# A change to a kernel

A Trainium2 kernel in raw Bass. Each change is traced through the code before it is run; then its result is given, and at the end why.

## The inputs

From the reference program:

~~~python
kernel_name = 'mk_seq_postln_d1_jaxref_r8_d150b4'
~~~

The reference program's inputs, by name, type and shape:

~~~text
L0_attn_x: float32 [16, 512, 128]
L0_attn_gamma: float32 [128]
L0_attn_w_q: float32 [128, 128]
L0_attn_w_kv: float32 [128, 256]
L0_attn_w_out: float32 [128, 128]
L0_ffn_w1_w: float32 [512, 128]
L0_ffn_w1_s: float32 [512]
L0_ffn_w2_w: float32 [512, 128]
L0_ffn_w2_s: float32 [512]
L0_ffn_h1_w: float32 [512, 512]
L0_ffn_h1_s: float32 [512]
L0_ffn_h2_w: float32 [512, 512]
L0_ffn_h2_s: float32 [512]
L0_ffn_w3_w: float32 [128, 512]
L0_ffn_w3_s: float32 [128]
~~~

## The kernel

This version passes the check below. Parts that the changes do not touch are left out, as marked.

~~~python
from contextlib import ExitStack
import concourse.bass as bass
from concourse import mybir
F32 = mybir.dt.float32
F32R = mybir.dt.float32r
ALU = mybir.AluOpType
ACT = mybir.ActivationFunctionType
AX = mybir.AxisListType
P = 128
H, DH = 8, 16
MAIN, PROD8, ONE, LIN = 128, 128, 136, 137
FEAT, DUP, HEAD = 153, 153, 160
SIG, DEN = 16, 17
VS = DH + 1
KV = P + H * VS
REST = FEAT - MAIN
LN_EPS, DEN_EPS, NORM_EPS = 1e-5, 1e-5, 1e-12
FRONT, MIDDLE, FFN, TAIL = range(4)
RING = (
    ("stateT", MIDDLE, 0), ("restT", MIDDLE, 1), ("xT", FRONT, 2), ("acc0", MIDDLE, 0), ("acc1", MIDDLE, 1),
    ("kv0", FRONT, 3), ("kv1", FRONT, 2), ("kv2", FRONT, 3), ("kv3", FRONT, 2), ("qT", FRONT, 0), ("out", MIDDLE, 1),
    ("sq0", FRONT, 2), ("sq1", FRONT, 1), ("rest0", FRONT, 3), ("sq2", FRONT, 0), ("sq3", FRONT, 2), ("sq4", FRONT, 1),
    ("rest1", FRONT, 3), ("sq5", FRONT, 0), ("sq6", FRONT, 2), ("state", FRONT, 1), ("sq7", FRONT, 3))
FPS = (
    ("a0", FFN, 0), ("b0", FFN, 1), ("a1", FFN, 2), ("b1", FFN, 3), ("a2", FFN, 0), ("b2", FFN, 1), ("a3", FFN, 2),
    ("b3", FFN, 3), ("yT", TAIL, 0), ("two0", FFN, 1), ("two1", FFN, 2), ("two2", FFN, 3), ("two3", FFN, 0),
    ("three0", FFN, 1), ("three1", FFN, 3), ("three2", FFN, 2), ("x1T", MIDDLE, 0), ("three3", FFN, 1), ("y", FFN, 3))
FIRST_ONLY = {"xT": 2}
ELSEWHERE = {(1, "kv2"), (1, "kv3"), (1, "qT")}
def is_positive(count):
    return not isinstance(count, int) or count > 0
def bank_of(table, what):
    return next(b for w, _, b in table if w == what)
def writes_before(table, batches, t, what, bank=None):
    if not isinstance(t, int):
        full = max([stage for _, stage, _ in table] + [FIRST_ONLY.get(w, 0) for w, _, _ in table])
        per_step = sum(bank in (None, b) and w not in FIRST_ONLY for w, _, b in table)
        return per_step * (t - full) + writes_before(table, batches, full, what, bank)
    at = [w for w, _, _ in table].index(what)
    return sum(bank in (None, b) and (step < t or n < at) and 0 <= step - stage < FIRST_ONLY.get(w, batches)
               and (step, w) not in ELSEWHERE
               for step in range(t + 1) for n, (w, stage, b) in enumerate(table))
def build(nc, x, xT, w_q, w_kv, w_out, w1t, w2t, h1t, h2t, w3t, scales, consts, sel_d, rn_rows, out):
    B, N, D = x.shape
    HID = w1t.shape[1]
    NT = N // P
    KT = HID // P
    assert D == P and H * DH == P and NT == 4 and KT == 4 and B % 2 == 0
    x_d = x.rearrange("b (p j) d -> b p j d", j=NT)
    x_res_d = x.rearrange("b (j p) d -> b p j d", j=NT)
# ... lines 51 to 53 left out
    with ExitStack() as ctx:
        def sb(name, shape, dt=F32):
            return ctx.enter_context(nc.sbuf_tensor(name, shape, dt))
        def sem(name):
            return ctx.enter_context(nc.semaphore(name))
        ring = ctx.enter_context(nc.psum_tensor("ring", [P, 4, 512], F32))
        fps = ctx.enter_context(nc.psum_tensor("fps", [P, 4, 512], F32))
        w_qkv_raw = sb("w_qkv_raw", [P, 3 * P])
        w_qkv = sb("w_qkv", [P, KV + P])
        w_qkv_hi = sb("w_qkv_hi", [P, KV + P], F32R)
        w_qkv_lo = sb("w_qkv_lo", [P, KV + P], F32R)
# ... lines 65 to 71 left out
        sel_raw = sb("sel_raw", [P, 5 * P])
        sel = sb("sel", [P, 5 * P], F32R)
# ... lines 74 to 80 left out
        WN = oh2 + KT * HID
        LOADS = (2, 1, 1, 1)
        w_parts = ((0, o3), (o3, oh1), (oh1, oh2), (oh2, WN))
        to_act = oh1 + 5 * N // 2
        CHECKS = ((0, o3, 0), (o3, oh1, 1), (oh1, to_act, 2), (to_act, oh2, 2), (oh2, WN, 3))
        w_hi = sb("w_hi", [P, WN], F32R)
        w_raw = sb("w_raw", [P, WN])
        x_nrm = sb("x_nrm", [P, NT, D])
# ... lines 89 to 92 left out
        rn = sb("rn", [P, NT])
        rn_row = sb("rn_row", [P, N])
        x_cols = sb("x_cols", [P, N])
        x_scaled = sb("x_scaled", [P, N])
        xn = sb("xn", [P, NT, D])
        xnT_hi = sb("xnT_hi", [P, N], F32R)
        xnT_lo = sb("xnT_lo", [P, N], F32R)
        v_one = sb("v_one", [P, NT, H, 2 * DH])
        phi_k = sb("phi_k", [P, NT, H, HEAD])
        k_half = sb("k_half", [P, 2, H])
        k_mid = sb("k_mid", [P, 2, H, DH])
        qT = [sb(f"qT{g}", [P, N], F32R) for g in range(2)]
# ... lines 105 to 122 left out
        x1T = [sb(f"x1T_{n}", [P, N], F32R) for n in ("hi", "lo")]
# ... lines 124 to 135 left out
        consts_loaded, scales_loaded, sel_loaded = sem("consts_loaded"), sem("scales_loaded"), sem("sel_loaded")
        sel_ready = sem("sel_ready")
        qkv_w_loaded, w_out_loaded = sem("qkv_w_loaded"), sem("w_out_loaded")
        ffn_w_loaded = [sem(f"ffn_w_loaded{n}") for n in range(4)]
        nrm_loaded, x1_nrm_loaded, res_loaded = sem("nrm_loaded"), sem("x1_nrm_loaded"), sem("res_loaded")
        cols_loaded, rn_stored, rn_row_loaded = sem("cols_loaded"), sem("rn_stored"), sem("rn_row_loaded")
        x_scaled_ready, x_lo_ready = sem("x_scaled_ready"), sem("x_lo_ready")
        stored = sem("stored")
        consts_set = sem("consts_set")
        qkv_w_ready = sem("qkv_w_ready")
        w_hi_ready = [sem(f"w_hi_ready{part}") for part in range(4)]
        front_full, front_free, q_front_ready = sem("front_full"), sem("front_free"), sem("q_front_ready")
        first_lo_ready, lo_sums_ready, lo_sums_added, lo_sum_ready = (
            sem(n) for n in ("first_lo_ready", "lo_sums_ready", "lo_sums_added", "lo_sum_ready"))
        sq_ready, ss_ready, ssc_ready, rn_ready, xn_ready = (
            sem(n) for n in ("sq_ready", "ss_ready", "ssc_ready", "rn_ready", "xn_ready"))
        x_hi_ready, q_hi_ready, q_lo_ready = sem("x_hi_ready"), sem("q_hi_ready"), sem("q_lo_ready")
        ring_full = sem("ring_full")
        ring_free = [sem(f"ring_free{b}") for b in range(4)]
        phi_k_ready, k_half_ready, k_mid_ready, k_small_ready = (
            sem(n) for n in ("phi_k_ready", "k_half_ready", "k_mid_ready", "k_small_ready"))
# ... lines 157 to 174 left out
        HALVES = (slice(0, N // 2), slice(N // 2, N))
        THREE_BANK, Y_BANK, YT_BANK = (1, 0), (3, 2), (1, 0)
        def peeled(step, t):
            step(t, t % 2, *(0 <= t - stage < B for stage in range(4)))
        def steps_from_2(eng, step):
            peeled(step, 2)
            with eng.Fori(0, B // 2 - 2) as r:
                for half in range(2):
                    step(2 * r + 3 + half, (1 + half) % 2, True, True, True, True)
            for t in range(B - 1, B + 3):
                peeled(step, t)
        def written(table, t, what):
            return writes_before(table, B, t, what) + 1
        def read(table, t, what):
            return writes_before(table, B, t, what, bank_of(table, what)) + 1
        def is_step(t, n):
            return isinstance(t, int) and t == n
        def x_tiles(t, tile):
            return tile[:, :] if t == 1 else tile[:, :].rearrange("c (p j) -> c j p", j=NT)
        def ring_tiles(t):
            bank = ring[:, bank_of(RING, "xT"), :]
            return bank if t == 1 else bank.rearrange("c (j p) -> c j p", j=NT)
        FRONT_BANK = {"kv2": 1, "kv3": 2, "qT": 3}
        def front_bank(t, what):
            return fps[:, FRONT_BANK[what], :] if is_step(t, 1) and what in FRONT_BANK else ring[:, bank_of(RING, what), :]
        def wait_kv(eng, t, j):
            if is_step(t, 1) and j >= 2:
                eng.wait_ge(front_free, j - 1)
            else:
                eng.wait_ge(ring_free[bank_of(RING, f"kv{j}")], read(RING, t, f"kv{j}"))
        W_CHUNKS = [(b - a) // N for a, b in w_parts]
        def weight_chunks(eng, part, chunks):
            eng.wait_ge(ffn_w_loaded[part], 16 * LOADS[part])
            for n in chunks:
                c = w_parts[part][0] + n * N
                yield w_hi[:, c:c + N], w_raw[:, c:c + N]
        def low_bits(a, b):
            return w_raw[:, a:b].bitcast(mybir.dt.uint16).rearrange("p (n two) -> p n two", two=2)[:, :, 0]
        def products(eng, j):
            base = phi_k[:, j, :, LIN:LIN + DH]
            part, (hs, hn), (es, en) = base.ap[0], base.ap[1], base.ap[2]
            fixed = bass.AP(base.tensor, base.offset, [part, [hs, hn], [0, 7], [es, en]])
            moved = bass.AP(base.tensor, base.offset + es, [part, [hs, hn], [1, 7], [es, en]])
            out = phi_k[:, j, :, DH:MAIN].rearrange("p h (s e) -> p h s e", e=DH)
            return eng.tensor_tensor(out, fixed, moved, ALU.mult)
        @block.sync
        def _(sp):
            sp.dma_start(x_nrm[:, :, :], x_d[0]).then_inc(nrm_loaded, 16)
            sp.dma_start(w_qkv_raw[:, 0:2 * P], w_kv).then_inc(qkv_w_loaded, 16)
            sp.dma_start(w_qkv_raw[:, 2 * P:], w_q).then_inc(qkv_w_loaded, 16)
            def load_ffn_weights(part, *weights):
                for o, w in weights:
                    k, n = w.shape[0] // P, w.shape[1]
                    sp.dma_start(w_raw[:, o:o + k * n].rearrange("p (k n) -> p k n", k=k),
                                 w.rearrange("(k p) n -> p k n", p=P)).then_inc(ffn_w_loaded[part], 16)
            def load_norm_parts(n):
                sp.wait_ge(sq_ready, n)
                sp.dma_start(x_nrm[:, :, :], x_d[bass.ds(n, 1)].rearrange("b p j d -> (b p) j d"))\
                    .then_inc(nrm_loaded, 16)
            def load_cols(n):
                if is_positive(n - 2):
                    sp.wait_ge(x_scaled_ready, n - 2)
                sp.dma_start(x_cols[:, :], xT[bass.ds(n, 1)].rearrange("b d n -> (b d) n")).then_inc(cols_loaded, 16)
            def spread_norms(n):
                sp.wait_ge(rn_ready, n + 1)
                sp.dma_start(rn_d, rn[:, :]).then_inc(rn_stored, 16)
                sp.wait_ge(rn_stored, 16 * (n - 1))
                sp.dma_start(rn_row[:, :], rn_all).then_inc(rn_row_loaded, 16)
            def load_residual(n):
                if is_positive(n):
                    sp.wait_ge(ring_free[bank_of(RING, "out")], read(RING, n, "out"))
                sp.dma_start(x_res[:, :, :], x_res_d[bass.ds(n, 1)].rearrange("b p j d -> (b p) j d"))\
                    .then_inc(res_loaded, 16)
            def step(t, par, front, middle, ffn, tail):
                if front and not is_step(t, B - 1):
                    if not is_step(t, 1):
                        load_norm_parts(t + 1)
                    load_cols(t + 1)
                    if not is_step(t, 1):
                        spread_norms(t + 1)
                if front:
                    load_residual(t)
                if is_step(t, 1):
                    spread_norms(2)
                if is_step(t, B + 2):
                    for half in range(2):
                        js = slice(2 * half, 2 * half + 2)
                        sp.wait_ge(z_scaled, half + 1)
                        sp.dma_start(out_d[B - 1][:, js, :], o_b[:, js, :]).then_inc(stored, 16)
                elif tail:
                    sp.wait_ge(out_ready, t - 2)
                    sp.dma_start(out_d[bass.ds(t - 3, 1)].rearrange("b p j d -> (b p) j d"), o_b[:, :, :])\
                        .then_inc(stored, 16)
            load_ffn_weights(0, (o1, w1t), (o2, w2t))
            load_ffn_weights(1, (o3, w3t))
            sp.dma_start(sel_raw[:, :], sel_d).then_inc(sel_loaded, 16)
            sp.dma_start(o_b[:, :, :], x_res_d[1]).then_inc(x1_nrm_loaded, 16)
            load_ffn_weights(2, (oh1, h1t))
            load_ffn_weights(3, (oh2, h2t))
            load_residual(0)
            sp.dma_start(w_o[:, :], w_out).then_inc(w_out_loaded, 16)
            sp.wait_ge(xn_ready, 1)
            sp.dma_start(x_nrm[:, :, :], x_d[2]).then_inc(nrm_loaded, 16)
            peeled(step, 1)
            steps_from_2(sp, step)
            sp.wait_ge(stored, 16 * (B + 1))
        @block.tensor
        def _(pe):
            def bank_wait(table, free, t, what):
                before = read(table, t, what) - 1
                if is_positive(before):
                    pe.wait_ge(free[bank_of(table, what)], before)
            def transpose_x(t):
                pe.wait_ge(xn_ready, t + 1)
                bank_wait(RING, ring_free, t, "xT")
                for j in range(NT):
                    mm = nc.tensor.transpose(ring[:, bank_of(RING, "xT"), j * P:(j + 1) * P], xn[:, j, :], ident)
                mm.then_inc(ring_full, 1)
                if is_step(t, 0):
                    keep_busy(256)
                    keep_busy(256)
            def project_kv(t, j):
                if j == 0 and not is_step(t, 0) and not is_step(t, 1):
                    pe.wait_ge(x_lo_ready, t - 1)
                elif j == 0:
                    pe.wait_ge(ring_free[bank_of(RING, "xT")], read(RING, t, "xT"))
                    if is_step(t, 0):
                        pe.wait_ge(qkv_w_ready, 7)
                if not (is_step(t, 1) and j >= 2):
                    bank_wait(RING, ring_free, t, f"kv{j}")
                for n, (x_part, w_part) in enumerate(((xnT_hi, w_qkv_hi), (xnT_hi, w_qkv_lo), (xnT_lo, w_qkv_hi))):
                    mm = nc.tensor.matmul(front_bank(t, f"kv{j}")[:, 0:KV], x_part[:, j * P:(j + 1) * P],
                                          w_part[:, 0:KV], start=(n == 0), stop=(n == 2))
                mm.then_inc(front_full if is_step(t, 1) and j >= 2 else ring_full, 1)
            def project_q(t):
                if not is_step(t, 1):
                    bank_wait(RING, ring_free, t, "qT")
                for n, (x_part, w_part) in enumerate(((xnT_hi, w_qkv_hi), (xnT_hi, w_qkv_lo), (xnT_lo, w_qkv_hi))):
                    mm = nc.tensor.matmul(front_bank(t, "qT"), w_part[:, KV:], x_part[:, :],
                                          start=(n == 0), stop=(n == 2))
                mm.then_inc(front_full if is_step(t, 1) else ring_full, 1)
            def wait_q_lo(t, g):
                if g == 0:
                    pe.wait_ge(q_lo_ready, t + 1)
                elif is_step(t, 1):
                    pe.wait_ge(q_front_ready, 1)
                else:
                    pe.wait_ge(ring_free[bank_of(RING, "qT")], read(RING, t, "qT"))
            def sums_of_q(t, f):
                g, l = f // 4, f % 4
                if f == 0 and is_step(t, 0):
                    pe.wait_ge(sel_ready, 1)
                if l == 0:
                    wait_q_lo(t, g)
                bank_wait(RING, ring_free, t, f"sq{f}")
                nc.tensor.matmul(ring[:, bank_of(RING, f"sq{f}"), :], sel[:, l * P:(l + 1) * P], qT[g][:, :],
                                 start=True, stop=True).then_inc(ring_full, 1)
                if is_step(t, 0) and 2 <= f < 7 or is_step(t, 1) and 2 <= f < 5:
                    keep_busy(P)
            def rest_of_q(t, g):
                wait_q_lo(t, g)
                bank_wait(RING, ring_free, t, f"rest{g}")
                nc.tensor.matmul(ring[:, bank_of(RING, f"rest{g}"), :], sel[:, 4 * P:5 * P], qT[g][:, :],
                                 start=True, stop=True).then_inc(ring_full, 1)
            def state(t, tiles=range(NT)):
                bank = bank_of(RING, "state")
                for j in tiles:
                    if j == 0:
                        bank_wait(RING, ring_free, t, "state")
                    pe.wait_ge(phi_k_ready, NT * t + j + 1)
                    pe.wait_ge(k_small_ready, 2 * t + j // 2 + 1)
# ... lines 346 to 351 left out
                if NT - 1 in tiles:
                    mm.then_inc(ring_full, 1)
            def transpose_state(t):
                pe.wait_ge(ring_free[bank_of(RING, "state")], read(RING, t - 1, "state"))
                bank_wait(RING, ring_free, t, "stateT")
                for g in range(2):
                    mm = nc.tensor.transpose(ring[:, bank_of(RING, "stateT"), g * P:(g + 1) * P],
                                             st[:, g, 0:MAIN], ident)
                mm.then_inc(ring_full, 1)
            def transpose_rest(t):
                pe.wait_ge(st_rest_ready, t)
                bank_wait(RING, ring_free, t, "restT")
                nc.tensor.transpose(ring[:, bank_of(RING, "restT"), 0:P],
                                    st_rest[:, :, :, :].rearrange("p g j f -> p (g j f)"), ident).then_inc(ring_full, 1)
            def apply_main(t):
                pe.wait_ge(ring_free[bank_of(RING, "stateT")], read(RING, t, "stateT"))
                for g in range(2):
                    bank_wait(RING, ring_free, t, f"acc{g}")
                for g in range(2):
                    for hh in range(4):
                        f = 4 * (hh // 2) + 2 * g + hh % 2
                        if (g, hh) == (1, 3):
                            pe.wait_ge(ring_free[bank_of(RING, "restT")], read(RING, t, "restT"))
                        nc.tensor.matmul(ring[32 * hh:32 * hh + 32, bank_of(RING, f"acc{g}"), :],
                                         w_main[:, g * P + 32 * hh:g * P + 32 * hh + 32], phiT[:, f, :],
# ... lines 377 to 385 left out
            def project_out(t):
                pe.wait_ge(att_ready, t)
                bank_wait(RING, ring_free, t, "out")
                for j in range(NT):
                    mm = nc.tensor.matmul(ring[:, bank_of(RING, "out"), j * P:(j + 1) * P],
                                          att[:, j * P:(j + 1) * P], w_o[:, :], start=True, stop=True)
                mm.then_inc(ring_full, 1)
            def transpose_x1(t, par):
                pe.wait_ge(x1_ready, t)
                bank_wait(FPS, f_free, t, "x1T")
                for j in range(NT):
                    mm = nc.tensor.transpose(fps[:, bank_of(FPS, "x1T"), j * P:(j + 1) * P], x1[par][:, j, :], ident)
                mm.then_inc(f_full, 1)
# ... lines 399 to 407 left out
            def layer1(t, m, in_full):
                for what, o in ((f"a{m}", o1), (f"b{m}", o2)):
                    bank_wait(FPS, f_free, t, what)
                    if what == "a0":
                        pe.wait_ge(f_free[bank_of(FPS, "x1T")], read(FPS, t - 1, "x1T"))
                    product(bank_of(FPS, what), o + m * P, x1T[0][:, :], x1T[1][:, :], True, True, in_full)\
                        .then_inc(f_full, 1)
# ... lines 415 to 429 left out
            def layer2(t, m, tiles, in_full):
                hidden(t, f"two{m}", oh1, HID, 0, None, m, tiles, in_full)
            def layer3(t, m, tiles, in_full):
                hidden(t, f"three{m}", oh2, HID, 1, "two", m, tiles, in_full)
            def layer4(t, tiles, in_full):
                hidden(t, "y", o3, D, 0, "three", 0, tiles, in_full)
            def transpose_y(t):
                pe.wait_ge(f_free[bank_of(FPS, "y")], read(FPS, t - 1, "y"))
                bank_wait(FPS, f_free, t, "yT")
                for j in range(NT):
                    mm = nc.tensor.transpose(fps[:, bank_of(FPS, "yT"), j * P:(j + 1) * P], yT[:, j * P:(j + 1) * P],
                                             ident)
                mm.then_inc(f_full, 1)
# ... lines 443 to 463 left out
            def last_transposes():
                for half in range(2):
                    pe.wait_ge(y_copied, half + 1)
                    for j in (2 * half, 2 * half + 1):
                        mm = nc.tensor.transpose(fps[:, YT_BANK[half], j * P:(j + 1) * P], yT[:, j * P:(j + 1) * P],
                                                 ident)
                    mm.then_inc(yT_full, 1)
            def steps_with(in_full):
                def step(t, par, front, middle, ffn, tail):
                    if is_step(t, 2):
# ... lines 474 to 481 left out
                        state(1, (0,))
                        pe.wait_ge(front_free, 2)
                        transpose_x1(1, 0)
                        sums_of_q(1, 5)
# ... lines 486 to 519 left out
                        project_kv(t, 2)
                        project_kv(t, 3)
                    if ffn:
                        layer2(t, 1, (0, 1, 2), in_full)
                        layer2(t, 0, (3,), in_full)
                        layer2(t, 1, (3,), in_full)
                    if front:
                        project_q(t)
                    if is_step(t, 0):
                        keep_busy(N)
                    if ffn:
                        layer2(t, 2, (0, 1, 2), in_full)
                    if middle:
                        project_out(t)
                    if ffn:
                        layer2(t, 2, (3,), in_full)
                        layer2(t, 3, (0, 1, 2, 3), in_full)
                    if front:
                        sums_of_q(t, 0)
# ... lines 539 to 587 left out
            def keep_busy(columns, bank=0, ones=v_one[:, :, :, :].rearrange("p j h e -> p (j h e)")):
                nc.tensor.matmul(fps[:, bank, 0:columns], ones[:, 0:P], ones[:, 0:columns], start=True, stop=True)
# ... lines 590 to 616 left out
        def _(act):
            def square(t):
                if is_step(t, 1):
                    act.wait_ge(x1_nrm_loaded, 16)
                elif is_step(t, 0):
                    act.wait_ge(nrm_loaded, 16)
                else:
                    act.wait_ge(nrm_loaded, 16 * t)
                if is_positive(t):
                    act.wait_ge(ss_ready, t)
                nc.scalar.activation(sq[:, :, :], o_b if is_step(t, 1) else x_nrm[:, :, :], ACT.Square)\
                    .then_inc(sq_ready, 1)
            def ring_copy(t, what, out, in_, scale=1.0, last=True):
                act.wait_ge(ring_full, written(RING, t, what))
                op = nc.scalar.activation(out, in_, ACT.Copy, scale=scale)
                if last:
                    op.then_inc(ring_free[bank_of(RING, what)], 1)
            def x_hi(t):
                act.wait_ge(ring_full, written(RING, t, "xT"))
                nc.scalar.activation(x_tiles(t, xnT_hi), ring_tiles(t), ACT.Copy).then_inc(x_hi_ready, 1)
            def copy_kv(t, j):
                bank = front_bank(t, f"kv{j}")
                k = bank[:, 0:P].rearrange("p (h e) -> p h e", e=DH)
                v = bank[:, P:KV].rearrange("p (h e) -> p h e", e=VS)
                if is_step(t, 1) and j >= 2:
                    act.wait_ge(front_full, j - 1)
                else:
                    act.wait_ge(ring_full, written(RING, t, f"kv{j}"))
                nc.scalar.activation(phi_k[:, j, :, LIN:LIN + DH], k, ACT.Copy)
                nc.scalar.activation(phi_k[:, j, :, DUP:HEAD], k[:, :, 0:HEAD - DUP], ACT.Copy)
                nc.scalar.activation(v_one[:, j, :, 0:VS], v, ACT.Copy)\
                    .then_inc(front_free if is_step(t, 1) and j >= 2 else ring_free[bank_of(RING, f"kv{j}")], 1)
            def copy_q(t):
                if is_step(t, 1):
                    act.wait_ge(front_full, 3)
                else:
                    act.wait_ge(ring_full, written(RING, t, "qT"))
                bank = front_bank(t, "qT")
                nc.scalar.activation(qT[0][0:64, :], bank[0:64, :], ACT.Copy).then_inc(q_hi_ready, 1)
                nc.scalar.activation(qT[1][64:P, :], bank[64:P, :], ACT.Copy).then_inc(q_hi_ready, 1)
            def square_sums(t, *tiles):
                for f in tiles:
                    act.wait_ge(ring_full, written(RING, t, f"sq{f}"))
                    bank = bank_of(RING, f"sq{f}")
                    nc.scalar.activation(phiT[:, f, :], ring[:, bank, :], ACT.Square).then_inc(ring_free[bank], 1)
            def square_rest(t, g):
                bank = bank_of(RING, f"rest{g}")
                act.wait_ge(ring_full, written(RING, t, f"rest{g}"))
                nc.scalar.activation(restq[g][:, :], ring[:, bank, :], ACT.Square, bias=shift_c)\
                    .then_inc(ring_free[bank], 1)
            def x1_hi(t):
                act.wait_ge(f_full, written(FPS, t, "x1T"))
                nc.scalar.activation(x1T[0][:, :], fps[:, bank_of(FPS, "x1T"), :], ACT.Copy).then_inc(x1hi_ready, 1)
            def weights_low_bits(n):
                a, b, part = CHECKS[n]
                for loaded in range(1, part + 1):
                    act.wait_ge(ffn_w_loaded[loaded], 16 * LOADS[loaded])
                if n > 1:
                    act.wait_ge(lo_sums_ready, n - 1)
                unused = hid[1][1][:, :, :].rearrange("p k n -> p (k n)")
                nc.scalar.activation(unused[:, 0:b - a], low_bits(a, b), ACT.Copy, accum_out=lo_sums[:, n:n + 1])\
                    .then_inc(lo_sums_ready, 1)
            def round_weights(part, chunks):
                for rounded, raw in weight_chunks(act, part, chunks):
                    nc.scalar.activation(rounded, raw, ACT.Copy).then_inc(w_hi_ready[part], 1)
            def state_copy(t):
                ring_copy(t, "state", st[:, :, :].rearrange("p g f -> p (g f)"),
                          ring[:, bank_of(RING, "state"), 0:2 * FEAT])
            def load_table(function, source=half_c):
                nc.scalar.activation(table_use[:, :], source, function)
            def silu(t, m):
                act.wait_ge(f_full, written(FPS, t, f"a{m}"))
                if m >= 2:
                    act.wait_ge(f_free[bank_of(FPS, f"b{m - 2}")], read(FPS, t, f"b{m - 2}"))
                nc.scalar.activation(gate[:, m % 2, :], fps[:, bank_of(FPS, f"a{m}"), :], ACT.Silu,
                                     scale=s1_c[:, m:m + 1]).then_inc(f_free[bank_of(FPS, f"a{m}")], 1)
            def gate_hi(t, m):
                act.wait_ge(f_free[bank_of(FPS, f"b{m}")], read(FPS, t, f"b{m}"))
                nc.scalar.activation(hid[0][0][:, m, :], h32[:, m, :], ACT.Copy).then_inc(hi_ready, 1)
# ... lines 696 to 704 left out
            def last_gelu(t):
                for half, cols in enumerate(HALVES):
                    act.wait_ge(half_full, half + 1)
                    bank = fps[:, THREE_BANK[half], 0:N // 2]
                    nc.scalar.activation(hid[0][0][:, 3, cols], bank, ACT.Gelu, scale=hs2_c[:, 3:4])\
                        .then_inc(half_hi_ready, 1)
                    nc.scalar.activation(bank, bank, ACT.Gelu, scale=hs2_c[:, 3:4]).then_inc(half_gelu_ready, 1)
            def last_copy():
                for half, cols in enumerate(HALVES):
                    act.wait_ge(y_full, half + 1)
                    nc.scalar.activation(yT[:, cols], fps[:, Y_BANK[half], 0:N // 2], ACT.Copy, scale=s3_c)\
                        .then_inc(y_copied, 1)
            def copy_y(t):
                act.wait_ge(f_full, written(FPS, t, "y"))
                nc.scalar.activation(yT[:, :], fps[:, bank_of(FPS, "y"), :], ACT.Copy, scale=s3_c)\
                    .then_inc(f_free[bank_of(FPS, "y")], 1)
            def step(t, par, front, middle, ffn, tail):
# ... lines 722 to 735 left out
                if middle:
                    square_sums(t - 1, 7)
                if ffn and not is_step(t, 2):
                    silu(t, 1)
                if middle:
                    ring_copy(t, "stateT", w_main[:, :], ring[:, bank_of(RING, "stateT"), 0:2 * P], half_c)
                    ring_copy(t, "restT", w_rest[:, :], ring[:, bank_of(RING, "restT"), 0:P])
                if is_step(t, 0) or is_step(t, 1):
                    x_hi(t)
                if is_step(t, 0):
                    act.wait_ge(sel_loaded, 16)
                    nc.scalar.activation(sel[:, :], sel_raw[:, :], ACT.Copy).then_inc(sel_ready, 1)
                if is_step(t, 1):
                    weights_low_bits(2)
                if ffn:
                    gate_hi(t, 0)
                    silu(t, 2)
                    gate_hi(t, 1)
                    silu(t, 3)
                    gate_hi(t, 2)
                    gate_hi(t, 3)
                if front:
                    copy_kv(t, 0)
                    copy_kv(t, 1)
                if ffn:
                    load_table(ACT.Gelu)
                if is_step(t, 1):
                    copy_q(t)
                if front:
                    copy_kv(t, 2)
                if is_step(t, 0):
                    copy_q(t)
                if front:
                    copy_kv(t, 3)
                if ffn and front and not is_step(t, B - 1):
                    square(t + 1)
                if ffn:
                    gelu(t, 0, 0)
                    gelu(t, 0, 1)
                if front and not is_step(t, 0) and not is_step(t, 1):
                    copy_q(t)
# ... lines 777 to 815 left out
                if front and not is_step(t, 0) and not is_step(t, 1):
                    square_sums(t, 6)
                if middle and not is_step(t, 1):
                    load_table(ACT.Silu)
            act.dma_start(col[:, :], scales).then_inc(scales_loaded, 16)
            act.dma_start(const[:, :], consts).then_inc(consts_loaded, 16)
            act.wait_ge(consts_set, 1)
            load_table(ACT.Square, v_one[:, 0, 0, 0:1])
            square(0)
            act.wait_ge(consts_loaded, 16)
            peeled(step, 0)
            peeled(step, 1)
            act.wait_ge(scales_loaded, 16)
            steps_from_2(act, step)
        @block.vector
        def _(dve):
            def sum_squares(t):
                dve.wait_ge(sq_ready, t + 1)
                nc.vector.tensor_reduce(ss[:, :], sq[:, :, :], AX.X, ALU.add).then_inc(ss_ready, 1)
                dve.wait_ge(ss_ready, t + 1)
                if is_positive(t):
                    dve.wait_ge(rn_ready, t)
                nc.vector.tensor_scalar(ssc[:, :], ss[:, :], NORM_EPS ** 2, 1.0 / D, ALU.max, ALU.mult)\
                    .then_inc(ssc_ready, 1)
            def phi_k_main(t, j):
                wait_kv(dve, t, j)
                products(nc.vector, j).then_inc(phi_k_ready, 1)
            def x_lo(t):
                bank = bank_of(RING, "xT")
                dve.wait_ge(x_hi_ready, t + 1)
                nc.vector.tensor_tensor(x_tiles(t, xnT_lo), ring_tiles(t), x_tiles(t, xnT_hi).bitcast(F32), ALU.subtract)\
                    .then_inc(ring_free[bank], 1)
            def q_lo(t, *groups):
                bank = front_bank(t, "qT")
                if 0 in groups:
                    dve.wait_ge(q_hi_ready, 2 * t + 1)
                    nc.vector.tensor_tensor(qT[0][64:P, :], bank[0:64, :], qT[0][0:64, :].bitcast(F32),
                                            ALU.subtract).then_inc(q_lo_ready, 1)
                if 1 in groups:
                    dve.wait_ge(q_hi_ready, 2 * t + 2)
                    nc.vector.tensor_tensor(qT[1][0:64, :], bank[64:P, :], qT[1][64:P, :].bitcast(F32),
                                            ALU.subtract)\
                        .then_inc(q_front_ready if is_step(t, 1) else ring_free[bank_of(RING, "qT")], 1)
            def normalise(t):
                for g in range(2):
                    bank = bank_of(RING, f"acc{g}")
                    dve.wait_ge(ring_full, written(RING, t, f"acc{g}"))
                    nc.vector.transpose(num_tok[:, g * N:(g + 1) * N], ring[:, bank, :]).then_inc(ring_free[bank], 1)
                num = num_tok.rearrange("p (g b e) -> p g b e", g=2, e=32)
                for g in range(2):
                    dve.wait_ge(ring_free[bank_of(RING, f"acc{g}")], read(RING, t, f"acc{g}"))
                nc.vector.tensor_scalar(den[:, :, :], num[:, :, :, DEN], DEN_EPS, None, ALU.max).then_inc(den_ready, 1)
                dve.wait_ge(den_ready, t)
# ... lines 869 to 875 left out
            def norm_scale(n, sm, mv2, rs, s_mv, s_rs, dst, ready):
                dve.wait_ge(s_mv, n + 1)
                dve.wait_ge(s_rs, n + 1)
                for j in range(NT):
                    op = nc.vector.tensor_scalar(dst[:, j, :], sm[:, j, :], mv2[:, j, 0:1], rs[:, j:j + 1],
                                                 ALU.subtract, ALU.mult)
                op.then_inc(ready, 1)
            def sum_x1(t):
                bank = bank_of(RING, "out")
                dve.wait_ge(res_loaded, 16 * t)
                dve.wait_ge(ring_full, written(RING, t, "out"))
                nc.vector.tensor_tensor(x1p[:, :, :].rearrange("p j d -> p (j d)"),
                                        x_res[:, :, :].rearrange("p j d -> p (j d)"), ring[:, bank, :],
                                        ALU.add).then_inc(ring_free[bank], 1)
# ... lines 890 to 917 left out
            def scale_z(t):
                if is_positive(t - 3):
                    dve.wait_ge(stored, 16 * (t - 3))
                norm_scale(t - 3, z, zmv, zrstd, zmv_ready, zrstd_ready, o_b, out_ready)
            def x1_lo(t):
                bank = bank_of(FPS, "x1T")
                dve.wait_ge(x1hi_ready, t)
                nc.vector.tensor_tensor(x1T[1][:, :], fps[:, bank, :], x1T[0][:, :].bitcast(F32),
                                        ALU.subtract).then_inc(f_free[bank], 1)
            def gate_mult(t, m):
                a, b = f"a{m}", f"b{m}"
                dve.wait_ge(f_full, written(FPS, t, b))
                dve.wait_ge(f_free[bank_of(FPS, a)], read(FPS, t, a))
                nc.vector.scalar_tensor_tensor(out=h32[:, m, :], in0=fps[:, bank_of(FPS, b), :],
                                               scalar=s2_c[:, m:m + 1], in1=gate[:, m % 2, :], op0=ALU.mult,
                                               op1=ALU.mult).then_inc(f_free[bank_of(FPS, b)], 1)
            def gate_lo(t, m):
                dve.wait_ge(hi_ready, KT * (t - 2) + m + 1)
                nc.vector.tensor_tensor(hid[0][1][:, m, :], h32[:, m, :], hid[0][0][:, m, :].bitcast(F32),
                                        ALU.subtract).then_inc(split_ready, 1)
            def gelu_tile(t, layer, m):
                bank = bank_of(FPS, f"{('two', 'three')[layer]}{m}")
                hi, lo = hid[1 - layer][0][:, m, :], hid[1 - layer][1][:, m, :]
                dve.wait_ge(gelu_ready, 2 * KT * (t - 2) + KT * layer + m + 1)
                nc.vector.tensor_tensor(lo, fps[:, bank, :], hi.bitcast(F32), ALU.subtract)\
                    .then_inc(f_free[bank], 1)
            def last_lo():
                for half, cols in enumerate(HALVES):
                    dve.wait_ge(half_gelu_ready, half + 1)
                    nc.vector.tensor_tensor(hid[0][1][:, 3, cols], fps[:, THREE_BANK[half], 0:N // 2],
                                            hid[0][0][:, 3, cols].bitcast(F32), ALU.subtract).then_inc(half_lo_ready, 1)
# ... lines 949 to 1033 left out
            def square_sums(t, f):
                bank = bank_of(RING, f"sq{f}")
                dve.wait_ge(ring_full, written(RING, t, f"sq{f}"))
                nc.vector.tensor_copy(phiT[:, f, :], ring[:, bank, :]).then_inc(sum_copied, 1)
                dve.wait_ge(sum_copied, 1)
                nc.vector.tensor_tensor(phiT[:, f, :], phiT[:, f, :], ring[:, bank, :], ALU.mult)\
                    .then_inc(ring_free[bank], 1)
            def round_weights(part, chunks):
                for rounded, raw in weight_chunks(dve, part, chunks):
                    nc.vector.tensor_copy(rounded, raw).then_inc(w_hi_ready[part], 1)
            def most_low_bits(n):
                a, b, part = CHECKS[n]
                dve.wait_ge(ffn_w_loaded[part], 16 * LOADS[part])
                nc.vector.tensor_reduce(lo_sums[:, n:n + 1], low_bits(a, b), AX.X, ALU.max).then_inc(first_lo_ready, 1)
            def first_step():
                x_lo(0)
                most_low_bits(0)
                phi_k_main(0, 0)
                phi_k_main(0, 1)
                q_lo(0, 0, 1)
                phi_k_main(0, 2)
                phi_k_main(0, 3)
                sum_squares(1)
                square_sums(0, 6)
            def second_step():
                most_low_bits(3)
                most_low_bits(4)
                round_weights(0, range(2))
                x_lo(1)
                dve.wait_ge(lo_sums_added, 1)
# ... lines 1064 to 1080 left out
            w_v = w_qkv[:, P:KV].rearrange("p (h e) -> p h e", e=VS)
            nc.vector.tensor_scalar(w_qkv[:, 0:P], w_qkv_raw[:, 0:P], gam_c, None, ALU.mult).then_inc(qkv_w_ready, 1)
            nc.vector.tensor_scalar(w_v[:, :, 0:DH], w_qkv_raw[:, P:2 * P].rearrange("p (h e) -> p h e", e=DH), gam_c,
                                    None, ALU.mult).then_inc(qkv_w_ready, 1)
            nc.vector.tensor_scalar(w_qkv[:, KV:], w_qkv_raw[:, 2 * P:], gam_c, DH ** -0.5, ALU.mult, ALU.mult)\
                .then_inc(qkv_w_ready, 1)
            dve.wait_ge(qkv_w_ready, 3)
            nc.vector.tensor_reduce(w_sum[:, :], w_qkv[:, 0:P].rearrange("p (h e) -> p h e", e=DH), AX.X, ALU.add)\
                .then_inc(qkv_w_ready, 1)
            dve.wait_ge(qkv_w_ready, 4)
            nc.vector.tensor_scalar(w_v[:, :, SIG], w_sum[:, :], 0.5, None, ALU.mult).then_inc(qkv_w_ready, 1)
            dve.wait_ge(qkv_w_ready, 5)
            nc.vector.tensor_copy(w_qkv_hi[:, :], w_qkv[:, :]).then_inc(qkv_w_ready, 1)
            dve.wait_ge(qkv_w_ready, 6)
            nc.vector.tensor_tensor(w_qkv_lo[:, :], w_qkv[:, :], w_qkv_hi[:, :].bitcast(F32), ALU.subtract)\
                .then_inc(qkv_w_ready, 1)
            first_step()
            second_step()
            steps_from_2(dve, step)
        @block.gpsimd
        def _(pool):
            def norm_of_x(t):
                pool.wait_ge(ssc_ready, t + 1)
                if is_positive(t - 2):
                    pool.wait_ge(rn_stored, 16 * (t - 2))
                nc.gpsimd.tensor_tensor(rn[:, :], ssc[:, :], neg_half, ALU.pow).then_inc(rn_ready, 1)
            def normed_x(t, x_part):
                norm_of_x(t)
                pool.wait_ge(rn_ready, t + 1)
                if is_positive(t):
                    pool.wait_ge(ring_full, written(RING, t - 1, "xT"))
                nc.gpsimd.tensor_tensor(xn[:, :, :], x_part, rn[:, :].unsqueeze(2).to_broadcast([P, NT, D]), ALU.mult)\
                    .then_inc(xn_ready, 1)
            def normed_cols(t):
                pool.wait_ge(cols_loaded, 16 * (t - 1))
                pool.wait_ge(rn_row_loaded, 16 * (t - 1))
                pool.wait_ge(ring_full, written(RING, t - 1, "qT"))
                nc.gpsimd.tensor_tensor(xnT_hi[:, :], x_cols[:, :], rn_row[:, :], ALU.mult).then_inc(x_hi_ready, 1)
                nc.gpsimd.tensor_tensor(x_scaled[:, :], x_cols[:, :], rn_row[:, :], ALU.mult).then_inc(x_scaled_ready, 1)
                pool.wait_ge(x_scaled_ready, t - 1)
                pool.wait_ge(x_hi_ready, t + 1)
                nc.gpsimd.tensor_tensor(xnT_lo[:, :], x_scaled[:, :], xnT_hi[:, :].bitcast(F32), ALU.subtract)\
                    .then_inc(x_lo_ready, 1)
            def k_small(t, pair):
# ... lines 1125 to 1131 left out
                nc.gpsimd.tensor_tensor(k_half[:, :, :], half_sum, neg_half[:, 0:2].unsqueeze(2).to_broadcast([P, 2, H]),
                                        ALU.subtract).then_inc(k_half_ready, 1)
                nc.gpsimd.tensor_tensor(phi_k[:, j0:j0 + 2, :, ONE], ones, half_sum, ALU.subtract)
                pool.wait_ge(k_half_ready, 2 * t + pair + 1)
                nc.gpsimd.tensor_tensor(k_mid[:, :, :, :], k, k_half[:, :, :].unsqueeze(3).to_broadcast([P, 2, H, DH]),
                                        ALU.subtract).then_inc(k_mid_ready, 1)
                nc.gpsimd.tensor_tensor(phi_k[:, j0:j0 + 2, :, PROD8:PROD8 + 8], k[:, :, :, 0:8], k[:, :, :, 8:16],
                                        ALU.mult)
# ... lines 1140 to 1142 left out
            def spread_rest(t):
                pool.wait_ge(ring_free[bank_of(RING, "state")], read(RING, t - 1, "state"))
                nc.gpsimd.tensor_tensor(st_rest[:, :, :, 0:REST],
                                        st[:, :, MAIN:FEAT].unsqueeze(2).to_broadcast([P, 2, 2, REST]),
                                        mask_rest.unsqueeze(1).to_broadcast([P, 2, 2, REST]), ALU.mult)\
                    .then_inc(st_rest_ready, 1)
            def round_weights(part, chunks):
                for rounded, raw in weight_chunks(pool, part, chunks):
                    nc.gpsimd.tensor_copy(rounded, raw).then_inc(w_hi_ready[part], 1)
            def inv_std(n, var_ready, var, rs, rs_ready):
                pool.wait_ge(var_ready, n + 1)
                nc.gpsimd.tensor_tensor(rs[:, :], var[:, :], neg_half[:, :], ALU.pow).then_inc(rs_ready, 1)
# ... lines 1155 to 1190 left out
def kernel(**inputs):
# ... lines 1192 to 1209 left out
    scale = _np.where(rest == ONE - MAIN, 1.0, 0.5)
# ... lines 1211 to 1224 left out
    for name, arr in data.items():
        arrays[f"in_{name}"] = arr
        args.append(nc.dram_tensor(f"in_{name}", arr.shape, _mybir.dt.from_np(arr.dtype), kind="ExternalInput").ap())
    args.append(nc.dram_tensor("rn_rows", [512], _mybir.dt.float32).ap())
    args.append(nc.dram_tensor("out_0", data["x"].shape, _mybir.dt.float32, kind="ExternalOutput").ap())
# ... lines 1230 to 1233 left out
~~~

## The check

Each version is built for the chip and then run in the instruction-level simulator with its race detector on. The run must end, and the outputs must be finite and agree with the reference within bounds. A version can fail by a data race, a semaphore race, a deadlock, NaN or inf, wrong values, a read of memory that it has not written, or a refusal by the build. The simulator fills memory that was never written with NaN and refuses most reads of bytes that still belong to an earlier tile.

## Change 1, to the kernel above

~~~diff
--- before.py
+++ after.py
@@ -26,7 +26,7 @@
     ("b3", FFN, 3), ("yT", TAIL, 0), ("two0", FFN, 1), ("two1", FFN, 2), ("two2", FFN, 3), ("two3", FFN, 0),
     ("three0", FFN, 1), ("three1", FFN, 3), ("three2", FFN, 2), ("x1T", MIDDLE, 0), ("three3", FFN, 1), ("y", FFN, 3))
 FIRST_ONLY = {"xT": 2}
-ELSEWHERE = {(1, "kv2"), (1, "kv3"), (1, "qT")}
+ELSEWHERE = {(0, "kv0"), (0, "kv1"), (0, "kv2"), (1, "kv2"), (1, "kv3"), (1, "qT")}
 def is_positive(count):
     return not isinstance(count, int) or count > 0
 def bank_of(table, what):
@@ -144,6 +144,8 @@
         consts_set = sem("consts_set")
         qkv_w_ready = sem("qkv_w_ready")
         w_hi_ready = [sem(f"w_hi_ready{part}") for part in range(4)]
+        raw_cols_loaded, raw_hi_ready, raw_lo_ready = sem("raw_cols_loaded"), sem("raw_hi_ready"), sem("raw_lo_ready")
+        raw_kv_full, raw_kv_free = sem("raw_kv_full"), sem("raw_kv_free")
         front_full, front_free, q_front_ready = sem("front_full"), sem("front_free"), sem("q_front_ready")
         first_lo_ready, lo_sums_ready, lo_sums_added, lo_sum_ready = (
             sem(n) for n in ("first_lo_ready", "lo_sums_ready", "lo_sums_added", "lo_sum_ready"))
@@ -190,16 +192,21 @@
         def is_step(t, n):
             return isinstance(t, int) and t == n
         def x_tiles(t, tile):
-            return tile[:, :] if t == 1 else tile[:, :].rearrange("c (p j) -> c j p", j=NT)
+            return tile[:, :]
         def ring_tiles(t):
             bank = ring[:, bank_of(RING, "xT"), :]
-            return bank if t == 1 else bank.rearrange("c (j p) -> c j p", j=NT)
+            return bank
         FRONT_BANK = {"kv2": 1, "kv3": 2, "qT": 3}
+        RAW_BANK = {"kv0": 1, "kv1": 2, "kv2": 3}
         def front_bank(t, what):
+            if is_step(t, 0) and what in RAW_BANK:
+                return fps[:, RAW_BANK[what], :]
             return fps[:, FRONT_BANK[what], :] if is_step(t, 1) and what in FRONT_BANK else ring[:, bank_of(RING, what), :]
         def wait_kv(eng, t, j):
             if is_step(t, 1) and j >= 2:
                 eng.wait_ge(front_free, j - 1)
+            elif is_step(t, 0) and j < 3:
+                eng.wait_ge(raw_kv_free, j + 1)
             else:
                 eng.wait_ge(ring_free[bank_of(RING, f"kv{j}")], read(RING, t, f"kv{j}"))
         W_CHUNKS = [(b - a) // N for a, b in w_parts]
@@ -219,9 +226,10 @@
             return eng.tensor_tensor(out, fixed, moved, ALU.mult)
         @block.sync
         def _(sp):
-            sp.dma_start(x_nrm[:, :, :], x_d[0]).then_inc(nrm_loaded, 16)
+            sp.dma_start(x_nrm[:, :, :], x_res_d[0]).then_inc(nrm_loaded, 16)
             sp.dma_start(w_qkv_raw[:, 0:2 * P], w_kv).then_inc(qkv_w_loaded, 16)
             sp.dma_start(w_qkv_raw[:, 2 * P:], w_q).then_inc(qkv_w_loaded, 16)
+            sp.dma_start(x_cols[:, :], xT[0]).then_inc(raw_cols_loaded, 16)
             def load_ffn_weights(part, *weights):
                 for o, w in weights:
                     k, n = w.shape[0] // P, w.shape[1]
@@ -234,6 +242,8 @@
             def load_cols(n):
                 if is_positive(n - 2):
                     sp.wait_ge(x_scaled_ready, n - 2)
+                else:
+                    sp.wait_ge(raw_lo_ready, 1)
                 sp.dma_start(x_cols[:, :], xT[bass.ds(n, 1)].rearrange("b d n -> (b d) n")).then_inc(cols_loaded, 16)
             def spread_norms(n):
                 sp.wait_ge(rn_ready, n + 1)
@@ -290,23 +300,29 @@
                 for j in range(NT):
                     mm = nc.tensor.transpose(ring[:, bank_of(RING, "xT"), j * P:(j + 1) * P], xn[:, j, :], ident)
                 mm.then_inc(ring_full, 1)
-                if is_step(t, 0):
-                    keep_busy(256)
-                    keep_busy(256)
             def project_kv(t, j):
                 if j == 0 and not is_step(t, 0) and not is_step(t, 1):
                     pe.wait_ge(x_lo_ready, t - 1)
+                elif j == 0 and is_step(t, 1):
+                    pe.wait_ge(ring_free[bank_of(RING, "xT")], read(RING, t, "xT"))
+                    pe.wait_ge(raw_kv_free, 3)
                 elif j == 0:
-                    pe.wait_ge(ring_free[bank_of(RING, "xT")], read(RING, t, "xT"))
-                    if is_step(t, 0):
-                        pe.wait_ge(qkv_w_ready, 7)
-                if not (is_step(t, 1) and j >= 2):
+                    pe.wait_ge(raw_hi_ready, 1)
+                    pe.wait_ge(raw_lo_ready, 1)
+                    pe.wait_ge(qkv_w_ready, 7)
+                if not (is_step(t, 1) and j >= 2 or is_step(t, 0) and j < 3):
                     bank_wait(RING, ring_free, t, f"kv{j}")
-                for n, (x_part, w_part) in enumerate(((xnT_hi, w_qkv_hi), (xnT_hi, w_qkv_lo), (xnT_lo, w_qkv_hi))):
+                x_hi, x_lo = x1T if is_step(t, 0) else (xnT_hi, xnT_lo)
+                for n, (x_part, w_part) in enumerate(((x_hi, w_qkv_hi), (x_hi, w_qkv_lo), (x_lo, w_qkv_hi))):
                     mm = nc.tensor.matmul(front_bank(t, f"kv{j}")[:, 0:KV], x_part[:, j * P:(j + 1) * P],
                                           w_part[:, 0:KV], start=(n == 0), stop=(n == 2))
-                mm.then_inc(front_full if is_step(t, 1) and j >= 2 else ring_full, 1)
+                if is_step(t, 0) and j < 3:
+                    mm.then_inc(raw_kv_full, 1)
+                else:
+                    mm.then_inc(front_full if is_step(t, 1) and j >= 2 else ring_full, 1)
             def project_q(t):
+                if is_step(t, 0):
+                    pe.wait_ge(ring_free[bank_of(RING, "xT")], read(RING, t, "xT"))
                 if not is_step(t, 1):
                     bank_wait(RING, ring_free, t, "qT")
                 for n, (x_part, w_part) in enumerate(((xnT_hi, w_qkv_hi), (xnT_hi, w_qkv_lo), (xnT_lo, w_qkv_hi))):
@@ -329,7 +345,9 @@
                 bank_wait(RING, ring_free, t, f"sq{f}")
                 nc.tensor.matmul(ring[:, bank_of(RING, f"sq{f}"), :], sel[:, l * P:(l + 1) * P], qT[g][:, :],
                                  start=True, stop=True).then_inc(ring_full, 1)
-                if is_step(t, 0) and 2 <= f < 7 or is_step(t, 1) and 2 <= f < 5:
+                if is_step(t, 0) and 2 <= f < 7:
+                    keep_busy(P, 0, w_qkv)
+                if is_step(t, 1) and 2 <= f < 5:
                     keep_busy(P)
             def rest_of_q(t, g):
                 wait_q_lo(t, g)
@@ -526,7 +544,7 @@
                     if front:
                         project_q(t)
                     if is_step(t, 0):
-                        keep_busy(N)
+                        keep_busy(3 * P, 0, w_qkv)
                     if ffn:
                         layer2(t, 2, (0, 1, 2), in_full)
                     if middle:
@@ -638,14 +656,23 @@
                 bank = front_bank(t, f"kv{j}")
                 k = bank[:, 0:P].rearrange("p (h e) -> p h e", e=DH)
                 v = bank[:, P:KV].rearrange("p (h e) -> p h e", e=VS)
+                scale, free = 1.0, ring_free[bank_of(RING, f"kv{j}")]
                 if is_step(t, 1) and j >= 2:
                     act.wait_ge(front_full, j - 1)
+                    free = front_free
+                elif is_step(t, 0):
+                    act.wait_ge(rn_ready, 1)
+                    scale = rn[:, j:j + 1]
+                    if j < 3:
+                        act.wait_ge(raw_kv_full, j + 1)
+                        free = raw_kv_free
+                    else:
+                        act.wait_ge(ring_full, written(RING, t, f"kv{j}"))
                 else:
                     act.wait_ge(ring_full, written(RING, t, f"kv{j}"))
-                nc.scalar.activation(phi_k[:, j, :, LIN:LIN + DH], k, ACT.Copy)
-                nc.scalar.activation(phi_k[:, j, :, DUP:HEAD], k[:, :, 0:HEAD - DUP], ACT.Copy)
-                nc.scalar.activation(v_one[:, j, :, 0:VS], v, ACT.Copy)\
-                    .then_inc(front_free if is_step(t, 1) and j >= 2 else ring_free[bank_of(RING, f"kv{j}")], 1)
+                nc.scalar.activation(phi_k[:, j, :, LIN:LIN + DH], k, ACT.Copy, scale=scale)
+                nc.scalar.activation(phi_k[:, j, :, DUP:HEAD], k[:, :, 0:HEAD - DUP], ACT.Copy, scale=scale)
+                nc.scalar.activation(v_one[:, j, :, 0:VS], v, ACT.Copy, scale=scale).then_inc(free, 1)
             def copy_q(t):
                 if is_step(t, 1):
                     act.wait_ge(front_full, 3)
@@ -742,9 +769,6 @@
                     ring_copy(t, "restT", w_rest[:, :], ring[:, bank_of(RING, "restT"), 0:P])
                 if is_step(t, 0) or is_step(t, 1):
                     x_hi(t)
-                if is_step(t, 0):
-                    act.wait_ge(sel_loaded, 16)
-                    nc.scalar.activation(sel[:, :], sel_raw[:, :], ACT.Copy).then_inc(sel_ready, 1)
                 if is_step(t, 1):
                     weights_low_bits(2)
                 if ffn:
@@ -764,6 +788,8 @@
                 if front:
                     copy_kv(t, 2)
                 if is_step(t, 0):
+                    act.wait_ge(sel_loaded, 16)
+                    nc.scalar.activation(sel[:, :], sel_raw[:, :], ACT.Copy).then_inc(sel_ready, 1)
                     copy_q(t)
                 if front:
                     copy_kv(t, 3)
@@ -822,7 +848,11 @@
             act.wait_ge(consts_set, 1)
             load_table(ACT.Square, v_one[:, 0, 0, 0:1])
             square(0)
+            act.wait_ge(raw_cols_loaded, 16)
+            nc.scalar.activation(x1T[0][:, :], x_cols[:, :], ACT.Copy).then_inc(raw_hi_ready, 1)
             act.wait_ge(consts_loaded, 16)
+            act.wait_ge(qkv_w_ready, 5)
+            nc.scalar.activation(w_qkv_hi[:, :], w_qkv[:, :], ACT.Copy).then_inc(qkv_w_ready, 1)
             peeled(step, 0)
             peeled(step, 1)
             act.wait_ge(scales_loaded, 16)
@@ -1047,10 +1077,10 @@
                 nc.vector.tensor_reduce(lo_sums[:, n:n + 1], low_bits(a, b), AX.X, ALU.max).then_inc(first_lo_ready, 1)
             def first_step():
                 x_lo(0)
-                most_low_bits(0)
                 phi_k_main(0, 0)
                 phi_k_main(0, 1)
                 q_lo(0, 0, 1)
+                most_low_bits(0)
                 phi_k_main(0, 2)
                 phi_k_main(0, 3)
                 sum_squares(1)
@@ -1090,7 +1120,9 @@
             dve.wait_ge(qkv_w_ready, 4)
             nc.vector.tensor_scalar(w_v[:, :, SIG], w_sum[:, :], 0.5, None, ALU.mult).then_inc(qkv_w_ready, 1)
             dve.wait_ge(qkv_w_ready, 5)
-            nc.vector.tensor_copy(w_qkv_hi[:, :], w_qkv[:, :]).then_inc(qkv_w_ready, 1)
+            dve.wait_ge(raw_hi_ready, 1)
+            nc.vector.tensor_tensor(x1T[1][:, :], x_cols[:, :], x1T[0][:, :].bitcast(F32), ALU.subtract)\
+                .then_inc(raw_lo_ready, 1)
             dve.wait_ge(qkv_w_ready, 6)
             nc.vector.tensor_tensor(w_qkv_lo[:, :], w_qkv[:, :], w_qkv_hi[:, :].bitcast(F32), ALU.subtract)\
                 .then_inc(qkv_w_ready, 1)
~~~

### Trace

1. Hunks in order.
 - `ELSEWHERE` gains (0,kv0), (0,kv1), (0,kv2), which alters ring counts.
 - Five semaphores are added.
 - `x_tiles` and `ring_tiles` lose the permuted view.
 - `RAW_BANK` puts kv0..kv2 of step 0 in `fps` banks 1, 2, 3, and `wait_kv` follows.
 - SP loads `x_nrm` from `x_res_d[0]` and `x_cols` from `xT[0]`. `load_cols` gains a wait.
 - PE loses two `keep_busy(256)`. `project_kv` reads `x1T` at step 0, and `project_q` gains a wait. Step-0 `keep_busy` reads `w_qkv`.
 - ACT scales the step-0 kv copies by `rn`, moves the `sel` copy, and writes `x1T[0]` and `w_qkv_hi`.
 - DVE moves `most_low_bits(0)` and writes `x1T[1]` instead of `w_qkv_hi`.

2. Token layout. `x_res_d` is "b (j p) d -> b p j d", so `x_nrm[p, j]` is token 128j+p. The transpose of `xn[:, j, :]` then fills ring columns 128j+p in natural order, which the identity `x_tiles` and `ring_tiles` keep. `xT[0]` is already natural, and tile j of `x1T` gives kv rows for tokens 128j+p. `rn[:, j:j+1]` holds the norm of token 128j+p. The scale matches its row for all four tiles; kv3 also comes from `x1T` and also gets the scale, since `elif is_step(t, 0)` covers j=3. The q path uses normalised `xnT_hi/lo`, so it needs no scale. Projection is linear and the SIG column is a weight sum, so scaling after it gives the same values.

3. Ring counts at t=0. The writes are now xT (1), kv3 (2), qT (3), sq0 (4) and on. PE increments `ring_full` for j=3 only, because j<3 goes to `raw_kv_full`. `copy_kv(0,3)` waits 2 and `copy_q(0)` waits 3, which agrees.
 Bank 2: kv3's `bank_wait` is `ring_free[2]` >= 1, met by `x_lo(0)`; its readers wait 2; sq0 waits 2.
 Bank 3: rest0 waits for nothing, as nothing wrote that bank before; rest1 waits 1 and sq7 waits 2. kv0 of step 1 waits 3, met by rest0, rest1 and sq7. Bank 2 for xT(1) waits 5: xT, kv3, sq0, sq3, sq6.
 For symbolic t, the base is `writes_before` at full=2, computed with the same exclusions of steps 0 and 1, so the middle and last trips shift equally on both sides.

4. Can `ring_free[2]` >= 1 in `project_q(0)` be met by another increment? Increment 2 is kv3's copy, whose matmul itself waited for `x_lo(0)`. The increments are chained and the count is monotone, so the wait always implies `x_lo(0)`. It also covers `xnT_hi`, since `x_lo` waits `x_hi_ready`.

5. `fps` banks 1 to 3. PE writes kv0, kv1 and kv2 there; ACT copies them after `raw_kv_full` 1, 2, 3 and raises `raw_kv_free`. `phi_k_main` reads only `phi_k`. The next writers are kv2, kv3 and qT of step 1, behind `pe.wait_ge(raw_kv_free, 3)` in `project_kv(1, 0)`, earlier on the same queue. Printed `keep_busy` calls use bank 0, so they do not touch a bank that ACT is reading.

6. Is `rn` overwritten before `copy_kv(0,3)` reads it? `norm_of_x(1)` on Pool waits `ssc_ready` 2. That comes from `sum_squares(1)`, which follows `phi_k_main(0, 3)` on DVE. That call waits `ring_free[2]` >= 2, raised by the v copy of kv3, the last scaled read of step 0 on ACT; the Trainium skill's PSUM page calls the ScalarE queue strict FIFO. The overwrite is therefore behind all twelve scaled reads. The first write is covered by `act.wait_ge(rn_ready, 1)`.

7. `x_cols`. The raw load raises `raw_cols_loaded` and ACT waits 16. DVE waits `raw_hi_ready`, then reads `x_cols` and raises `raw_lo_ready`. `load_cols(2)` has n-2=0, so it takes the new wait on `raw_lo_ready`; both readers are finished by then. `load_cols(3)` waits `x_scaled_ready` 1 as before. `cols_loaded` is not touched by the raw load, so `normed_cols(2)` waiting 16 still means the load of batch 2.

8. `x1T`. ACT writes [0], DVE writes [1], and PE waits both semaphores before `project_kv(0, 0)`. The next printed writer is `x1_hi`, behind `f_full` of a PE transpose issued after the step-0 projections. `x1_lo` follows `x1hi_ready`. No overwrite comes early. The tiles are F32R [P, N], the same type as `xnT_hi`, so the matmul pairings are unchanged in type.

9. `qkv_w_ready`. DVE gives 1 to 5, ACT waits 5 and gives 6, DVE waits 6 and gives 7, PE waits 7. Does this cycle with `raw_hi_ready`? ACT raises `raw_hi_ready` after `square(0)` and the DMA, before its own wait for 5. DVE's 1 to 5 need no ACT result in the printed lines. No cycle appears. Each increment follows its predecessor, so no wait has two possible makers.

10. `keep_busy(3 * P, 0, w_qkv)`. KV = 128+8·17 = 264, so `w_qkv` has 392 columns and 384 are read. Columns 0:128, then 16 plus the SIG column per head (17 = VS), then KV: onward are all written by increments 1 to 5. PE has passed wait 7. The output is 384 fp32, under one bank of 512. With the two 256-column calls gone, nothing printed waited on them.

11. Operand legality. `scale=rn[:, j:j+1]` is a [P,1] fp32 pointer on an ACTIVATE Copy; the Trainium skill's ScalarE page allows a per-partition pointer scale. DVE's new subtract reads SBUF inputs that both start in quadrant 0, so the VectorE page's hang condition does not arise.

12. Moved instructions. `sel` is now copied after `copy_kv(0,2)` and before `copy_q(0)`; PE's `sel_ready` wait comes at `sums_of_q(0, 0)`, while kv and q projections do not need it. The `sel_raw` DMA is issued before any SP wait. `most_low_bits(0)` after `q_lo` depends only on a DMA; its `first_lo_ready` consumer is not printed, but `most_low_bits(3)` and (4) come later still on DVE.

13. Step 0 as a chain: `xn_ready`, transpose, `x_hi`, `x_lo`, while raw kv0..kv2 run; kv3 after `x_lo`; q after kv3; ACT copies kv0, kv1, kv2, `sel`, q, kv3. DVE runs `phi_k_main` 0 and 1, `q_lo`, then 2 and 3. Each wait's producer is ahead of it without a loop. `xnT_hi` is rewritten by `x_hi(1)` only after the xT(1) count, which follows `project_q(0)` on PE.

14. The opening of `k_small` and parts of `steps_with` are left out. A Pool wait on kv there that bypassed `wait_kv` would miss the new semaphore; the printed lines do not show one. The riskiest new access is the ACT read of the single `rn` buffer, closed by `phi_k_main(0, 3)` standing before `sum_squares(1)`. No fault is found, so the forecast is that the version passes.

Verdict before the run: it passes the check (chance of passing: 83 in 100).

### Result

The version passed the check. It also gave the right result on a Trainium2 chip.

## Why change 1 passed

A near version failed with a data race:

~~~text
RaceCondition: Single-core race (core 0)
READ(v_one) without proper synchronization with prior op WRITE(v_one) which is Activation instruction #10, but this READ is only synchronized with Activation instructions through #7.
Prior Instruction I-3684 : ACT Activation out=[dt.float32@v_one_set:[[1024, 128], [32, 8], [1, 17]]] in=[dt.float32@fps_set+640:[[2048, 128], [1, 136]], 0, dt.float32@rn_set:[[4, 128], [1, 1]], 0] func=ActivationFunctionType.Copy  update:S[raw_kv_free]++1
[cut]
~~~

From that version to this one:

~~~diff
--- before.py
+++ after.py
@@ -346,5 +346,7 @@
                 nc.tensor.matmul(ring[:, bank_of(RING, f"sq{f}"), :], sel[:, l * P:(l + 1) * P], qT[g][:, :],
                                  start=True, stop=True).then_inc(ring_full, 1)
-                if is_step(t, 0) and 2 <= f < 7 or is_step(t, 1) and 2 <= f < 5:
+                if is_step(t, 0) and 2 <= f < 7:
+                    keep_busy(P, 0, w_qkv)
+                if is_step(t, 1) and 2 <= f < 5:
                     keep_busy(P)
             def rest_of_q(t, g):
@@ -543,5 +545,5 @@
                         project_q(t)
                     if is_step(t, 0):
-                        keep_busy(N)
+                        keep_busy(3 * P, 0, w_qkv)
                     if ffn:
                         layer2(t, 2, (0, 1, 2), in_full)
~~~

The change makes kv0 to kv2 of step 0 leave `ring_free` and signal through `raw_kv_free`. The place where it could most easily break is PE's filler matmul `keep_busy`, whose default operand is `v_one`, the buffer that `copy_kv` writes on ACT. In the near version `keep_busy(N)` after `project_q(0)`, and the `keep_busy(P)` calls in `sums_of_q(0, f)`, still read `v_one`. The message names the prior write: the v copy with input `fps_set+640`, scale from `rn_set`, and `update:S[raw_kv_free]++1`. PE was ordered with ACT only through #7, and that write is #10.

The reading instruction is cut from the message; likely it is `keep_busy(N)`, the first of the altered calls. At step 0 PE's printed waits before it are on `xn_ready`, `ring_free` of bank 2, `raw_hi_ready`, `raw_lo_ready` and `qkv_w_ready`; none requires a `raw_kv_free` count.

This version reads `w_qkv` instead: `keep_busy(3 * P, 0, w_qkv)` and `keep_busy(P, 0, w_qkv)`. All 392 columns are written by DVE before PE's `pe.wait_ge(qkv_w_ready, 7)`, and no printed line writes them again. At step 1 `v_one` stays, and `pe.wait_ge(raw_kv_free, 3)` orders the three rerouted copies. The deciding rule, that a read needs a semaphore path from another engine's write, fits the message.

The trace in hindsight. Step 10 comes nearest: it shows that `w_qkv` is written before PE's wait for 7. It never says why the operand had to leave `v_one`, so the risk the near version exposes is only half closed.

Step 14 ranks the `rn` read as "the riskiest new access"; its closing line holds, but the near run failed on `v_one`.

Step 8 says "PE waits both semaphores before"; that is true. Recounted: KV 264, `w_qkv` 392 columns, 384 read; bank 2 before xT(1) is five writes.

Step 12 leaves the `first_lo_ready` consumer open and step 14 the opening of `k_small`; the pass settles both for the simulator, and the right result on the chip agrees.

To carry over. When a producer's completion moves to another semaphore, list every reader of the buffers it writes, dummy matmuls with default operands included, and check that each still has a wait path from that producer.
